# A change to a kernel

A Trainium2 kernel in raw Bass. Each change is traced through the code before it is run; then its result is given, and at the end why.

## The inputs

From the reference program:

~~~python
kernel_name = 'mk_adj_preln_d2_adj_r2_700eb2'
~~~

The reference program's inputs, by name, type and shape:

~~~text
x: float32 [6144, 128]
adj: float32 [6144, 6144]
L0_gnn_u: float32 [6144, 2]
L0_gnn_W1: float32 [128, 128]
L0_gnn_b1: float32 [128]
L0_gnn_W2: float32 [128, 128]
L0_gnn_b2: float32 [128]
L0_gnn_Wg: float32 [256, 128]
L0_gnn_bg: float32 [128]
L0_gnn_Wn: float32 [128, 2]
L0_gnn_bn: float32 [2]
L0_gnn_g_in: float32 [128]
L0_gnn_b_in: float32 [128]
L0_gnn_g_out: float32 [128]
L0_gnn_b_out: float32 [128]
L1_gnn_W: float32 [128, 128]
L1_gnn_b: float32 [128]
L1_gnn_a_s: float32 [128, 1]
L1_gnn_a_r: float32 [128, 1]
~~~

## The kernel

This version passes the check below. Parts that the changes do not touch are left out, as marked.

~~~python
from contextlib import ExitStack
# ... lines 2 to 8 stand in the diff
AX = mybir.AxisListType
P = 128
# ... lines 11 to 17 stand in the diff
class Steps:
    def __init__(self, sem, names):
        self.sem, self.names = sem, list(names)
        assert len(set(self.names)) == len(self.names)
    def at(self, n, name):
        return n * len(self.names) + self.names.index(name) + 1
    def all(self, rounds):
        return rounds * len(self.names)
# ... lines 26 to 29 left out
def per_tile(stat, width):
    return stat.unsqueeze(2).broadcast_to([stat.shape[0], stat.shape[1], width])
def per_column(row, tiles):
    return row.unsqueeze(1).broadcast_to([row.shape[0], tiles, row.shape[1]])
def build(nc, x, adj, u, W1, b1, W2, b2, Wg, bg, Wn, bn, g_in, b_in, g_out, b_out, W, b, a_s, a_r, out):
    N, D = x.shape
    NT = N // P
    GT = 4
    NG = NT // GT
    CW = 1024
    NC = N // CW
    SLOTS0 = 3
    UB = 2
    UC = CW // P // UB
    UG = NC * UC
    PW = GT * P
    PTL = CW // P
    NP = NT // PTL
    HALF = N // 2
    SLOTS1 = 4
    VB = 6
    VU = NT // VB
    NQ = NT // 2
    NI = NT // SLOTS1
    assert D == P and NC % SLOTS0 == 0 and UG % 2 == 0 and NP == NC and VU == 8 and NC * CW == N
    with ExitStack() as ctx:
        def sb(name, shape, dt=F32):
# ... lines 57 to 64 stand in the diff
        r_col = sb("r_col", [P, GT])
        gate = sb("gate", [P, NT])
        ident = sb("ident", [P, P])
        wcat = sb("wcat", [P, 2, 2 * P])
        wn_sb = sb("wn_sb", [P, 2])
        wT = sb("wT", [P, P])
        wraw = sb("wraw", [P, P])
        bcat = sb("bcat", [P, 2 * P])
        rows = sb("rows", [P, 7, P])
        ROW = {n: rows[:, i, :] for i, n in enumerate(("b2", "g_in", "b_in", "g_out", "b_out", "b", "a_s"))}
        ar_row = sb("ar_row", [P, P])
        bn_row = sb("bn_row", [P, 2])
        noise = sb("noise", [P, NT, 2])
        lstat = sb("lstat", [P, 10, PTL])
# ... lines 79 to 111 stand in the diff
        oT = sb("oT", [P, 2 * P])
        x1_in = sb("x1_in", [P, 2, P])
        fin = sb("fin", [P, 2, P])
        psum = ctx.enter_context(nc.psum_tensor("psum", [P, 8 * BANK], F32))
        def bank(i, n=1):
            return psum[:, i * BANK:(i + n) * BANK]
        turning0 = [bank(0, 2), bank(2, 2)]
        acc0 = bank(4)
        ep = [bank(5), bank(6), bank(7)]
        turning1 = [bank(0, 3), bank(3, 3)]
        acc1 = [bank(6)[:, 0:2 * P], bank(7)[:, 0:2 * P]]
        final = [bank(6)[:, 2 * P:4 * P], bank(7)[:, 2 * P:4 * P]]
        carry = nc.dram_tensor("carry", (N, 3 * P), F32, kind="Internal").ap()
        x_mid = nc.dram_tensor("x_mid", (N, D), F32, kind="Internal").ap()
        def by_tile(a):
            return a.rearrange("(t p) d -> p t d", p=P)
        consts_in = sem("consts_in")
# ... lines 129 to 146 stand in the diff
            *(f"gpre{t}" for t in range(GT)), *(f"view2_{t}" for t in range(GT)),
            "gap", "one_plus", "sigmoid", "mixed", "fused", "resid",
            *ln_vector_steps("out"), "normed", "scaled", "shifted", "x_mid",
            *ln_vector_steps("next"), "h1", "H", "Hs", "s", "Hr", "r", "r_wide"])
        epi_act = Steps(sem("epi_act"), ["exp", *ln_scalar_steps("out"), *ln_scalar_steps("next"), "h1T", "r_row"])
        epi_pe = Steps(sem("epi_pe"), ["mix01", "mix23", "turn", "H", "r_row"])
        carry_loaded = sem("carry_loaded")
        x_mid_stored = sem("x_mid_stored")
# ... lines 155 to 168 stand in the diff
        waits_met = sem("waits_met")
        def met(engine):
            engine.sem_inc(waits_met, 1)
        def at_slot(i, s):
            return i + s // SLOTS1, s % SLOTS1
        block = ctx.enter_context(nc.Block())
        @block.sync
        def _(sp):
            def load_piece(n):
                if n >= 2:
                    sp.wait_ge(piece_vec.sem, piece_vec.at(n - 2, "center_x"))
                sp.dma_start(tiles(x8[n % 2], PTL), by_tile(x)[:, n * PTL:(n + 1) * PTL, :]).then_inc(x_loaded[n % 2], 16)
            def store_carry(n):
                sp.wait_ge(piece_vec.sem, piece_vec.at(n, "mix3"))
                sp.dma_start(by_tile(carry)[:, n * PTL:(n + 1) * PTL, :], carry8).then_inc(carry_stored, 16)
# ... lines 184 to 222 left out
            sp.wait_ge(carry_stored, 16 * NP)
# ... lines 224 to 230 left out
            adj_tiles = adj.rearrange("(t p) c -> t p c", p=P)
            def load_half(k, s, c):
                sp.dma_start(slot[s][:, c * HALF:(c + 1) * HALF],
                             adj_tiles[k, :, c * HALF:(c + 1) * HALF]).then_inc(half_full[s][c], 16)
            for s in range(SLOTS1):
                if s == 0:
# ... lines 237 to 246 stand in the diff
                for q in range(2):
                    for c in range(2):
                        sp.wait_ge(probs_turned, (2 * i + q - 2) * VU + (c + 1) * (VU // 2))
                        for s in (2 * q, 2 * q + 1):
                            load_half(SLOTS1 * i + s, s, c)
        @block.gpsimd
        def _(pool):
# ... lines 254 to 257 left out
            pool.wait_ge(x_mid_stored, 16 * NG)
# ... lines 259 to 267 left out
        def _(act):
            def ln_scalar(steps, vec, n, tag, src, dst, stat):
                act.wait_ge(vec.sem, vec.at(n, f"center_{tag}"))
                act.activation(dst, src, ACT.Square).then_inc(steps.sem, 1)
                act.wait_ge(vec.sem, vec.at(n, f"power_{tag}"))
                act.activation(stat[3], stat[2], ACT.Ln, scale=1.0 / D, bias=eps[:, 0:1]).then_inc(steps.sem, 1)
                act.wait_ge(steps.sem, steps.at(n, f"log_{tag}"))
                act.activation(stat[4], stat[3], ACT.Exp, scale=-0.5).then_inc(steps.sem, 1)
            act.preload_act_table_set(TABLES)
            act.wait_ge(noise_vec.sem, noise_vec.at(0, "clipped"))
            act.activation(noise[:], noise[:], ACT.Ln).then_inc(noise_act.sem, 1)
            act.wait_ge(noise_act.sem, noise_act.at(0, "log"))
            act.activation(noise[:], noise[:], ACT.Ln, scale=-1.0, bias=eps[:, 1:2]).then_inc(noise_act.sem, 1)
# ... lines 281 to 289 stand in the diff
                        act.activation(xnT8[:, i * BANK:(i + 1) * BANK], ep[i], ACT.Copy).then_inc(piece_act.sem, 1)
                def exps():
                    act.wait_ge(piece_vec.sem, piece_vec.at(n, "zsub"))
                    act.activation(zbuf[:, 1], zbuf[:, 0], ACT.Exp).then_inc(piece_act.sem, 1)
                return [norms_x, norms_h, copies, exps]
            def evacuate(g, v, first):
                n = g * UG + v
# ... lines 297 to 303 stand in the diff
            estat = [lstat[:, i, 0:GT] for i in range(10)]
            def epi_exp(g):
                act.wait_ge(epi_vec.sem, epi_vec.at(g, f"view2_{GT - 1}"))
                act.activation(fg, fg, ACT.Exp, scale=-1.0).then_inc(epi_act.sem, 1)
            def epi_turn(g):
                act.wait_ge(epi_pe.sem, epi_pe.at(g, "turn"))
                act.activation(h1T, ep[2], ACT.Copy).then_inc(epi_act.sem, 1)
            def epi_r(g):
                act.wait_ge(epi_pe.sem, epi_pe.at(g, "r_row"))
                act.activation(r_row[:, bass.ts(g, PW)], ep[1], ACT.Copy).then_inc(epi_act.sem, 1)
            def epilogue(g):
                return {1: [lambda: epi_exp(g)],
                        5: [lambda: ln_scalar(epi_act, epi_vec, g, "out", dlt, sq, estat)],
                        11: [lambda: ln_scalar(epi_act, epi_vec, g, "next", dlt, sq, estat)],
                        15: [lambda: epi_turn(g)],
                        21: [lambda: epi_r(g)]}
# ... lines 320 to 335 stand in the diff
                        f()
            copy_acc(NG - 1)
# ... lines 338 to 350 stand in the diff
                n = (2 * i + s // 2) * VU + v
# ... lines 352 to 376 stand in the diff
            pe.wait_ge(consts_in, 16 * 16)
            pe.transpose(ep[2][:, P:2 * P], wraw[:], ident[:]).then_inc(wT_turned, 1)
            def piece_turn(n):
                pe.wait_ge(piece_vec.sem, piece_vec.at(n, "xn"))
                for i in range(2):
                    if n >= 1:
                        pe.wait_ge(piece_vec.sem, piece_vec.at(n - 1, f"mix{2 + i}"))
                    for t in range(4):
                        mm = pe.transpose(ep[i][:, t * P:(t + 1) * P], tiles(xn8, PTL)[:, 4 * i + t, :], ident[:])
                    mm.then_inc(piece_pe.sem, 1)
            def piece_logits(n):
                if n == 0:
                    pe.wait_ge(wT_ready, 1)
                pe.wait_ge(piece_act.sem, piece_act.at(n, "xnT1"))
                for t in range(PTL):
                    mm = pe.matmul(ep[2][:, 2 * t:2 * t + 2], xnT8[:, t * P:(t + 1) * P], wn_sb[:], start=True, stop=True)
                mm.then_inc(piece_pe.sem, 1)
            def piece_mix(n):
                for i in range(4):
                    if i >= 2:
                        pe.wait_ge(piece_vec.sem, piece_vec.at(n, f"mix{i - 2}"))
                    for t in range(2):
                        mm = pe.matmul(ep[i % 2][:, t * 2 * P:(t + 1) * 2 * P], xnT8[:, (2 * i + t) * P:(2 * i + t + 1) * P],
                                       wcat[:, 0, :], start=True, stop=True)
                    mm.then_inc(piece_pe.sem, 1)
            def turn(g, v, first):
                n = g * UG + v
                c, w = v // UC, v % UC
                s = c % SLOTS0
# ... lines 406 to 412 stand in the diff
                                          ring[s][:, t, (w * UB + j) * P:(w * UB + j + 1) * P], ident[:])
# ... lines 414 to 427 stand in the diff
                    pe.wait_ge(acc_copied, g + 1)
                    pe.wait_ge(piece_vec.sem, piece_vec.all(NP))
                for t in range(2):
                    mm = pe.matmul(ep[i][:, t * 2 * P:(t + 1) * 2 * P], rawT[:, (2 * i + t) * P:(2 * i + t + 1) * P],
                                   wcat[:, 1, :], start=True, stop=True)
                mm.then_inc(epi_pe.sem, 1)
            def epi_turn(g):
                pe.wait_ge(epi_vec.sem, epi_vec.at(g, "h1"))
                for t in range(GT):
                    mm = pe.transpose(ep[2][:, t * P:(t + 1) * P], h1[:, t * P:(t + 1) * P], ident[:])
                mm.then_inc(epi_pe.sem, 1)
            def epi_h(g):
                pe.wait_ge(epi_act.sem, epi_act.at(g, "h1T"))
                for t in range(GT):
                    mm = pe.matmul(ep[0][:, t * P:(t + 1) * P], h1T[:, t * P:(t + 1) * P], wT[:], start=True, stop=True)
                mm.then_inc(epi_pe.sem, 1)
            def epi_r(g):
                pe.wait_ge(epi_vec.sem, epi_vec.at(g, "r_wide"))
                for t in range(GT):
                    mm = pe.matmul(ep[1][:, t * P:(t + 1) * P], dlt[:, t * P:(t + 1) * P], ident[:], start=True, stop=True)
                mm.then_inc(epi_pe.sem, 1)
            def epilogue(g):
                return {0: [lambda: epi_mix(g, 0), lambda: epi_mix(g, 1)], 14: [lambda: epi_turn(g)],
                        16: [lambda: epi_h(g)], 20: [lambda: epi_r(g)]}
            piece_turn(0)
# ... lines 453 to 464 stand in the diff
                    turn(g, v, False)
                    if v == 0:
                        gather(g - 1, UG - 1, False)
                    else:
                        gather(g, v - 1, False)
                    for f in todo.get(v - 1, []):
# ... lines 471 to 475 left out
            def turn1(q, qs, v, first):
# ... lines 477 to 479 left out
                if not (first and v < 2):
                    pe.wait_ge(probT_ready[v % 2], q * (VU // 2) + v // 2)
                for j in range(VB):
                    for t in range(2):
                        mm = pe.transpose(turning1[v % 2][:, (2 * j + t) * P:(2 * j + t + 1) * P],
                                          slot[2 * qs + t][:, (v * VB + j) * P:(v * VB + j + 1) * P], ident[:])
                mm.then_inc(probs_turned, 1)
            def gather1(q, qs, v):
                pe.wait_ge(probT_ready[v % 2], q * (VU // 2) + v // 2 + 1)
                for j in range(VB):
                    blk = v * VB + j
                    mm = pe.matmul(acc1[qs], feats[:, blk, :], probT[v % 2][:, j * 2 * P:(j + 1) * 2 * P],
# ... lines 492 to 498 stand in the diff
            def pair(q, qs, first):
                for v in range(VU):
                    turn1(q, qs, v, first)
                    if v == 0 and not first:
                        gather1(q - 1, 1 - qs, VU - 1)
                    if v >= 1:
# ... lines 505 to 507 left out
            pe.wait_ge(epi_vec.sem, epi_vec.all(NG))
            pe.wait_ge(epi_act.sem, epi_act.all(NG))
# ... lines 510 to 517 left out
        def _(vec):
            def ln_vector(steps, acts, n, tag, src, center, sq_, stat, tl, ready=None):
                ssum, nmean, power, _, seed, var, s2, s2v, fix, rstd = stat
                def done(name):
                    vec.wait_ge(steps.sem, steps.at(n, name))
                vec.tensor_reduce(ssum, src, AX.X, ALU.add).then_inc(steps.sem, 1)
                done(f"sum_{tag}")
                vec.tensor_scalar(nmean, ssum, -1.0 / D, None, ALU.mult).then_inc(steps.sem, 1)
                done(f"mean_{tag}")
                vec.tensor_tensor(tiles(center, tl), src, per_tile(nmean, D), ALU.add).then_inc(steps.sem, 1)
                vec.wait_ge(acts.sem, acts.at(n, f"square_{tag}"))
                vec.tensor_reduce(power, tiles(sq_, tl), AX.X, ALU.add).then_inc(steps.sem, 1)
                done(f"power_{tag}")
                vec.tensor_scalar(var, power, 1.0 / D, LN_EPS, ALU.mult, ALU.add).then_inc(steps.sem, 1)
                vec.wait_ge(acts.sem, acts.at(n, f"seed_{tag}"))
                vec.tensor_tensor(s2, seed, seed, ALU.mult).then_inc(steps.sem, 1)
                done(f"seed2_{tag}")
                vec.tensor_tensor(s2v, s2, var, ALU.mult).then_inc(steps.sem, 1)
                done(f"seed2var_{tag}")
                vec.tensor_scalar(fix, s2v, -0.5, 1.5, ALU.mult, ALU.add).then_inc(steps.sem, 1)
# ... lines 538 to 566 stand in the diff
                if n == 0:
# ... lines 568 to 573 stand in the diff
                vec.tensor_tensor(z, ep[2][:, 0:2 * PTL].rearrange("p (t k) -> p t k", k=2),
                                  noise[:, n * PTL:(n + 1) * PTL, :], ALU.add).then_inc(ps.sem, 1)
                done("z")
                vec.tensor_tensor(zmax, z[:, :, 0], z[:, :, 1], ALU.max).then_inc(ps.sem, 1)
                done("zmax")
                vec.tensor_tensor(z, z, per_tile(zmax, 2), ALU.subtract).then_inc(ps.sem, 1)
                vec.wait_ge(piece_act.sem, piece_act.at(n, "exp"))
                vec.tensor_tensor(esum, e[:, :, 0], e[:, :, 1], ALU.add).then_inc(ps.sem, 1)
                done("esum")
                vec.reciprocal(erec, esum).then_inc(ps.sem, 1)
                done("erec")
                vec.tensor_tensor(p1, e[:, :, 1], erec, ALU.mult).then_inc(ps.sem, 1)
                vec.tensor_tensor(hard, z[:, :, 1], z[:, :, 0], ALU.is_gt).then_inc(ps.sem, 1)
                done("hard")
                vec.tensor_tensor(ysum, hard, p1, ALU.add).then_inc(ps.sem, 1)
# ... lines 589 to 605 stand in the diff
            def epi_view2(g):
                es = epi_vec
                vec.wait_ge(carry_loaded, 32 * (g + 1))
                for t in range(GT):
                    if t % 2 == 0:
                        vec.wait_ge(epi_pe.sem, epi_pe.at(g, ("mix01", "mix23")[t // 2]))
                    ps = ep[t // 2][:, (t % 2) * 2 * P:(t % 2) * 2 * P + P]
                    vec.scalar_tensor_tensor(tiles(fg)[:, t, :], ps, gate[:, bass.ds(g * GT + t, 1)],
                                             carry_in[:, t, 0:P], ALU.mult, ALU.add).then_inc(es.sem, 1)
                for t in range(GT):
                    ps = ep[t // 2][:, (t % 2) * 2 * P + P:(t % 2 + 1) * 2 * P]
                    vec.scalar_tensor_tensor(tiles(v2)[:, t, :], ps, gate[:, bass.ds(g * GT + t, 1)],
                                             ROW["b2"], ALU.mult, ALU.add).then_inc(es.sem, 1)
            def epi_fuse(g):
                es = epi_vec
                def done(name):
                    vec.wait_ge(es.sem, es.at(g, name))
# ... lines 623 to 630 left out
            def epi_resid(g):
                es = epi_vec
                def done(name):
                    vec.wait_ge(es.sem, es.at(g, name))
# ... lines 635 to 641 left out
            def epi_x_mid(g):
                es = epi_vec
                def done(name):
                    vec.wait_ge(es.sem, es.at(g, name))
                vec.tensor_tensor(tiles(y), tiles(dlt), per_tile(estat[9], D), ALU.mult).then_inc(es.sem, 1)
                done("normed")
                vec.tensor_tensor(tiles(y), tiles(y), per_column(ROW["g_out"], GT), ALU.mult).then_inc(es.sem, 1)
                done("scaled")
                vec.tensor_tensor(tiles(y), tiles(y), per_column(ROW["b_out"], GT), ALU.add).then_inc(es.sem, 1)
                done("shifted")
                vec.tensor_tensor(y, y, x_in, ALU.add).then_inc(es.sem, 1)
                done("x_mid")
            def epi_norm_next(g):
                es = epi_vec
                ln_vector(es, epi_act, g, "next", tiles(y), dlt, sq, estat, GT)
                vec.scalar_tensor_tensor(tiles(h1), tiles(dlt), 0.0, per_tile(estat[9], D),
                                         ALU.max, ALU.mult).then_inc(es.sem, 1)
            def epi_heads(g):
                es = epi_vec
# ... lines 661 to 666 stand in the diff
                vec.tensor_tensor(tiles(fg), H, per_column(ROW["a_s"], GT), ALU.mult).then_inc(es.sem, 1)
                done("Hs")
                vec.tensor_reduce(s_col[:, bass.ts(g, GT)], tiles(fg), AX.X, ALU.add).then_inc(es.sem, 1)
                vec.tensor_tensor(tiles(v2), H, per_column(ar_row[:], GT), ALU.mult).then_inc(es.sem, 1)
                done("Hr")
# ... lines 672 to 686 stand in the diff
            epi_fuse(NG - 1)
            epi_resid(NG - 1)
            epi_norm_out(NG - 1)
            epi_x_mid(NG - 1)
            epi_norm_next(NG - 1)
            epi_heads(NG - 1)
            def score(i, s, c, first):
# ... lines 694 to 717 stand in the diff
                vec.tensor_reduce(rinv[:], sums[:, 2 * qs:2 * qs + 2, :], AX.X, ALU.add).then_inc(fv.sem, 1)
                vec.wait_ge(fv.sem, fv.at(q, "total"))
                vec.reciprocal(rinv[:], rinv[:]).then_inc(fv.sem, 1)
                vec.wait_ge(fv.sem, fv.at(q, "rinv"))
                vec.wait_ge(fin_turned, q + 1)
                vec.wait_ge(xm_loaded, 16 * (q + 1))
                vec.tensor_tensor(fin[:], tiles(final[qs], 2), per_tile(rinv[:], P), ALU.mult).then_inc(fv.sem, 1)
                vec.wait_ge(fv.sem, fv.at(q, "scaled"))
                vec.tensor_tensor(fin[:], fin[:], x1_in[:], ALU.add).then_inc(fv.sem, 1)
            def step(i, s, first):
# ... lines 728 to 749 stand in the diff
        'L1_gnn_W', 'L1_gnn_b', 'L1_gnn_a_s', 'L1_gnn_a_r']
def kernel(**inputs):
    import numpy as _np
    import concourse.bacc as _bacc
    from concourse import mybir as _mybir
# ... lines 755 to 765 left out
~~~

## The check

Each version is built for the chip and then run in the instruction-level simulator with its race detector on. The run must end, and the outputs must be finite and agree with the reference within bounds. A version can fail by a data race, a semaphore race, a deadlock, NaN or inf, wrong values, a read of memory that it has not written, or a refusal by the build. The simulator fills memory that was never written with NaN and refuses most reads of bytes that still belong to an earlier tile.

## Change 1, to the kernel above

~~~diff
--- before.py
+++ after.py
@@ -2,7 +2,7 @@
 import concourse.bass as bass
 from concourse import mybir
 F32 = mybir.dt.float32
-BF16 = mybir.dt.bfloat16
+F32R = mybir.dt.float32r
 U8 = mybir.dt.uint8
 ALU = mybir.AluOpType
 ACT = mybir.ActivationFunctionType
@@ -11,7 +11,8 @@
 BANK = 512
 U_FLOOR = 1e-10
 LN_EPS = 1e-5
-NEG = -9000000000000000.0
+UNIT = 2.0 ** -53
+STEEP = -3.0e38
 LOWEST = -3.0e38
 SLOPE = 0.2
 TABLES = "natural_log_exp_and_others"
@@ -57,8 +58,6 @@
             return ctx.enter_context(nc.sbuf_tensor(name, shape, dt))
         def sem(name):
             return ctx.enter_context(nc.semaphore(name))
-        stage = sb("stage", [P, SLOTS1 * N])
-        work = sb("work", [P, 11264])
         feats = sb("feats", [P, NT, D])
         r_row = sb("r_row", [P, N])
         s_col = sb("s_col", [P, NT])
@@ -79,33 +78,35 @@
         zbuf = sb("zbuf", [P, 2, PTL, 2])
         zstat = sb("zstat", [P, 6, PTL])
         eps = sb("eps", [P, 2])
-        ring = [stage[:, s * GT * CW:(s + 1) * GT * CW].rearrange("p (t c) -> p t c", t=GT) for s in range(SLOTS0)]
-        xg0 = SLOTS0 * GT * CW
-        gated = stage[:, xg0:xg0 + NT * D].rearrange("p (t d) -> p t d", t=NT)
-        e0 = xg0 + NT * D
-        carry_in = stage[:, e0:e0 + GT * 3 * P].rearrange("p (t d) -> p t d", t=GT)
-        e0 += GT * 3 * P
-        def epi(i):
-            return stage[:, e0 + i * PW:e0 + (i + 1) * PW]
+        ones = sb("ones", [P, 1])
         def tiles(a, n=GT):
             return a.rearrange("p (t d) -> p t d", t=n)
-        x_in, rawT, fg, v2, dlt, y, sq, h1, h1T = (epi(i) for i in range(9))
-        assert e0 + 9 * PW <= SLOTS1 * N
-        turned = [work[:, i * UB * PW:(i + 1) * UB * PW] for i in range(2)]
-        w0 = 2 * UB * PW
-        PX = PTL * D
-        def piece(i, n=1):
-            return work[:, w0 + i * PX:w0 + (i + n) * PX]
-        x8 = [piece(0), piece(1)]
-        c8, sq8, xn8, xnT8 = piece(2), piece(3), piece(4), piece(5)
-        carry8 = piece(6, 3).rearrange("p (t d) -> p t d", t=PTL)
-        assert w0 + 9 * PX <= 11264
+        with ExitStack() as l0:
+            def sb0(name, shape, dt=F32):
+                return l0.enter_context(nc.sbuf_tensor(name, shape, dt))
+            ring_mem = sb0("ring_mem", [P, SLOTS0 * GT * CW])
+            ring = [ring_mem[:, s * GT * CW:(s + 1) * GT * CW].rearrange("p (t c) -> p t c", t=GT)
+                    for s in range(SLOTS0)]
+            gated_hi = sb0("gated_hi", [P, NT, D], F32R)
+            gated_lo = sb0("gated_lo", [P, NT, D], F32R)
+            turned_hi = [sb0(f"turned_hi{i}", [P, UB * PW], F32R) for i in range(2)]
+            turned_lo = [sb0(f"turned_lo{i}", [P, UB * PW], F32R) for i in range(2)]
+            PX = PTL * D
+            scratch = sb0("scratch", [P, 7 * PX])
+        x8 = [scratch[:, i * PX:(i + 1) * PX] for i in range(2)]
+        xn8, sq8 = (scratch[:, i * PX:(i + 1) * PX] for i in (2, 3))
+        xnT8 = sq8
+        carry8 = tiles(scratch[:, 4 * PX:7 * PX], PTL)
+        carry_in = tiles(scratch[:, 0:GT * 3 * P])
+        e0 = GT * 3 * P
+        x_in, rawT, fg, v2, dlt, y, sq, h1, h1T = (scratch[:, e0 + i * PW:e0 + (i + 1) * PW] for i in range(9))
+        assert e0 + 9 * PW <= 7 * PX
+        stage = sb("stage", [P, SLOTS1 * N])
         slot = [stage[:, s * N:(s + 1) * N] for s in range(SLOTS1)]
-        mbias = [work[:, i * HALF // 2:(i + 1) * HALF // 2].bitcast(BF16) for i in range(2)]
-        p0 = HALF
-        probT = [work[:, p0 + i * VB * 2 * P:p0 + (i + 1) * VB * 2 * P] for i in range(2)]
-        assert p0 + 4 * VB * P <= 11264
+        probT = [sb(f"probT{i}", [P, VB * 2 * P]) for i in range(2)]
+        mask = [sb(f"mask{i}", [P, HALF], U8) for i in range(2)]
         maxes = sb("maxes", [P, 2])
+        top = sb("top", [P, 1])
         negmax = sb("negmax", [P, SLOTS1])
         sums = sb("sums", [P, SLOTS1, 2])
         rinv = sb("rinv", [P, 2])
@@ -129,18 +130,20 @@
         noise_in = sem("noise_in")
         x_loaded = [sem("x_loaded0"), sem("x_loaded1")]
         ident_ready = sem("ident_ready")
-        noise_vec = Steps(sem("noise_vec"), ["eps_log", "eps_ln", "clipped", "bias"])
+        noise_vec = Steps(sem("noise_vec"), ["eps_log", "eps_ln", "one", "clipped", "bias"])
         noise_act = Steps(sem("noise_act"), ["log", "loglog"])
+        attend_ready = sem("attend_ready")
         wT_turned, wT_ready = sem("wT_turned"), sem("wT_ready")
         piece_vec = Steps(sem("piece_vec"), [
             *ln_vector_steps("x"), "h", *ln_vector_steps("h"), "normed", "scaled", "xn",
-            "z", "zmax", "zsub", "esum", "erec", "p1", "hard", "y", "gate", "gated", "mix0", "mix1", "mix2", "mix3"])
+            "z", "zmax", "zsub", "esum", "erec", "p1", "hard", "y", "gate", "gated", "hi", "lo", "mix0", "mix1", "mix2", "mix3"])
         piece_act = Steps(sem("piece_act"), [*ln_scalar_steps("x"), *ln_scalar_steps("h"), "xnT0", "xnT1", "exp"])
         piece_pe = Steps(sem("piece_pe"), ["turn0", "turn1", "logits", "mix0", "mix1", "mix2", "mix3"])
         carry_stored = sem("carry_stored")
         chunk_full = [sem(f"chunk_full{s}") for s in range(SLOTS0)]
         blocks_turned = sem("blocks_turned")
-        turned_ready = [sem("turned_ready0"), sem("turned_ready1")]
+        lo_ready = [sem("lo_ready0"), sem("lo_ready1")]
+        hi_ready = [sem("hi_ready0"), sem("hi_ready1")]
         unit_summed = sem("unit_summed")
         acc_copied = sem("acc_copied")
         epi_vec = Steps(sem("epi_vec"), [
@@ -155,14 +158,15 @@
         half_full = [[sem(f"half_full{s}_{c}") for c in range(2)] for s in range(SLOTS1)]
         leaky_ready = sem("leaky_ready")
         mask_ready = sem("mask_ready")
+        sums_copied = sem("sums_copied")
         product_ready = sem("product_ready")
         half_max = sem("half_max")
-        max_ready = sem("max_ready")
+        top_ready, max_ready = sem("top_ready"), sem("max_ready")
         exp_done = sem("exp_done")
         probs_turned = sem("probs_turned")
         probT_ready = [sem("probT_ready0"), sem("probT_ready1")]
         probs_summed = sem("probs_summed")
-        fin_vec = Steps(sem("fin_vec"), ["oT", "total", "rinv", "scaled", "out"])
+        fin_vec = Steps(sem("fin_vec"), ["total", "rinv", "scaled", "out"])
         fin_turned = sem("fin_turned")
         xm_loaded = sem("xm_loaded")
         out_stored = sem("out_stored")
@@ -237,10 +241,6 @@
                     sp.wait_ge(blocks_turned, NG * UG)
                 if s == 2:
                     sp.wait_ge(unit_summed, NG * UG)
-                    sp.wait_ge(epi_vec.sem, epi_vec.all(NG))
-                    sp.wait_ge(epi_act.sem, epi_act.all(NG))
-                    sp.wait_ge(epi_pe.sem, epi_pe.all(NG))
-                    sp.wait_ge(x_mid_stored, 16 * NG)
                 for c in range(2):
                     load_half(s, s, c)
             with sp.Fori(1, NI) as i:
@@ -281,9 +281,9 @@
             def piece_steps(n):
                 st = [lstat[:, i, :] for i in range(10)]
                 def norms_x():
-                    ln_scalar(piece_act, piece_vec, n, "x", c8, sq8, st)
+                    ln_scalar(piece_act, piece_vec, n, "x", xn8, sq8, st)
                 def norms_h():
-                    ln_scalar(piece_act, piece_vec, n, "h", c8, sq8, st)
+                    ln_scalar(piece_act, piece_vec, n, "h", xn8, sq8, st)
                 def copies():
                     for i in range(2):
                         act.wait_ge(piece_pe.sem, piece_pe.at(n, f"turn{i}"))
@@ -297,7 +297,7 @@
                 act.wait_ge(blocks_turned, n + 1)
                 if not (first and v < 2):
                     act.wait_ge(unit_summed, n - 1)
-                act.activation(turned[v % 2], turning0[v % 2], ACT.Copy).then_inc(turned_ready[v % 2], 1)
+                act.activation(turned_hi[v % 2][:], turning0[v % 2], ACT.Copy).then_inc(hi_ready[v % 2], 1)
             def copy_acc(g):
                 act.wait_ge(unit_summed, (g + 1) * UG)
                 act.activation(rawT, acc0, ACT.Copy).then_inc(acc_copied, 1)
@@ -320,16 +320,16 @@
             for f in piece_steps(0):
                 f()
             for c in range(NC):
-                nxt = piece_steps(c + 1) if c + 1 < NP else []
+                norms_x, norms_h, copies, exps_z = piece_steps(min(c + 1, NP - 1))
+                between = [[norms_x], [norms_h], [copies, exps_z], []] if c + 1 < NP else [[]] * UC
                 for w in range(UC):
-                    if w < len(nxt):
-                        nxt[w]()
                     evacuate(0, c * UC + w, True)
+                    for f in between[w]:
+                        f()
             with act.Fori(1, NG) as g:
                 todo = epilogue(g - 1)
                 for v in range(UG):
-                    if v % 2 == 0:
-                        evacuate(g, v, False)
+                    evacuate(g, v, False)
                     if v == 0:
                         copy_acc(g - 1)
                     for f in todo.get(v, []):
@@ -338,13 +338,20 @@
             for fs in epilogue(NG - 1).values():
                 for f in fs:
                     f()
+            def masks(i, s, c, first=False):
+                i, s = at_slot(i, s)
+                act.wait_ge(half_full[s][c], 16 * (i + 1))
+                if not first:
+                    act.wait_ge(half_max, 2 * (SLOTS1 * i + s) + c - 1)
+                act.activation(mask[c][:], slot[s][:, c * HALF:(c + 1) * HALF], ACT.Relu,
+                               scale=STEEP, bias=ones[:]).then_inc(mask_ready, 1)
             def exps(i, s, c, first):
                 i, s = at_slot(i, s)
                 act.wait_ge(max_ready, SLOTS1 * i + s + 1)
                 if c == 0 and not first:
                     act.wait_ge(fin_vec.sem, fin_vec.at(2 * i + s // 2 - 2, "total"))
                 half = slot[s][:, c * HALF:(c + 1) * HALF]
-                act.activation(half, half, ACT.Exp, bias=negmax[:, s:s + 1],
+                act.activation(half, half, ACT.Exp, bias=negmax[:, s:s + 1], scale=1.0 / UNIT,
                                accum_out=sums[:, s, c:c + 1]).then_inc(exp_done, 1)
             def evacuate1(i, s, v, first):
                 i, s = at_slot(i, s)
@@ -352,25 +359,42 @@
                 act.wait_ge(probs_turned, n + 1)
                 if not (first and v < 2):
                     act.wait_ge(probs_summed, n - 1)
-                act.activation(probT[v % 2], turning1[v % 2], ACT.Copy).then_inc(probT_ready[v % 2], 1)
-            def step(i, s, start=False, fresh=False):
+                act.activation(probT[v % 2][:], turning1[v % 2], ACT.Copy).then_inc(probT_ready[v % 2], 1)
+            def copy_sums(q, qs):
+                act.wait_ge(probs_summed, VU * (q + 1))
+                if not (isinstance(q, int) and q == 0):
+                    act.wait_ge(fin_turned, q)
+                act.activation(oT[:], acc1[qs], ACT.Copy).then_inc(sums_copied, 1)
+            def step(i, s, start=False, fresh=False, last=False, here=True):
                 quarter = VU // 2 * (s % 2)
                 for c in range(2):
                     if not (start and s == 0):
                         exps(i, s - 1, c, start or fresh)
+                    if c == 0 and here:
+                        masks(i, s, 1, start and s == 0)
+                    if c == 1 and not last:
+                        masks(i, s + 1, 0, False)
                     if not (start and s < 2):
                         for v in (quarter + 2 * c, quarter + 2 * c + 1):
                             evacuate1(i, s - 2, v, start and s == 2)
-            for s in range(1, SLOTS1):
+                            if v == 1 and not start:
+                                j, t = at_slot(i, s - 4)
+                                copy_sums(2 * j + t // 2, t // 2)
+            act.wait_ge(unit_summed, NG * UG)
+            act.wait_ge(epi_vec.sem, epi_vec.all(NG))
+            act.wait_ge(epi_pe.sem, epi_pe.all(NG))
+            masks(0, 0, 0, True)
+            for s in range(SLOTS1):
                 step(0, s, start=True)
             step(1, 0, fresh=True)
             with act.Fori(1, NI - 1) as i:
                 for s in range(1, SLOTS1 + 1):
                     step(*at_slot(i, s))
             for s in range(1, SLOTS1 + 1):
-                step(NI - 1, s) if s < SLOTS1 else step(NI, 0)
+                step(NI - 1, s, last=s >= SLOTS1 - 1, here=s < SLOTS1)
             for v in range(VU // 2, VU):
                 evacuate1(NI - 1, 2, v, False)
+            copy_sums(NQ - 1, 1)
         @block.tensor
         def _(pe):
             pe.wait_ge(ident_ready, 2)
@@ -406,7 +430,7 @@
                 if w == 0:
                     pe.wait_ge(chunk_full[s], 16 * (g * (NC // SLOTS0) + c // SLOTS0 + 1))
                 if not (first and v < 2):
-                    pe.wait_ge(turned_ready[v % 2], g * (UG // 2) + v // 2)
+                    pe.wait_ge(lo_ready[v % 2], g * (UG // 2) + v // 2)
                 for j in range(UB):
                     for t in range(GT):
                         mm = pe.transpose(turning0[v % 2][:, j * PW + t * P:j * PW + (t + 1) * P],
@@ -414,14 +438,19 @@
                 mm.then_inc(blocks_turned, 1)
             def gather(g, v, first):
                 if first and v % UC == 0:
-                    pe.wait_ge(piece_vec.sem, piece_vec.at(v // UC, "gated"))
+                    pe.wait_ge(piece_vec.sem, piece_vec.at(v // UC, "lo"))
                 if v == 0 and not first:
                     pe.wait_ge(acc_copied, g)
-                pe.wait_ge(turned_ready[v % 2], g * (UG // 2) + v // 2 + 1)
+                pe.wait_ge(hi_ready[v % 2], g * (UG // 2) + v // 2 + 1)
                 for j in range(UB):
                     blk = v * UB + j
-                    mm = pe.matmul(acc0, gated[:, blk, :], turned[v % 2][:, j * PW:(j + 1) * PW],
-                                   start=blk == 0, stop=blk == NT - 1)
+                    cols = slice(j * PW, (j + 1) * PW)
+                    pe.matmul(acc0, gated_hi[:, blk, :], turned_hi[v % 2][:, cols], start=blk == 0, stop=False)
+                    pe.matmul(acc0, gated_lo[:, blk, :], turned_hi[v % 2][:, cols], start=False, stop=False)
+                    if j == 0:
+                        pe.wait_ge(lo_ready[v % 2], g * (UG // 2) + v // 2 + 1)
+                    mm = pe.matmul(acc0, gated_hi[:, blk, :], turned_lo[v % 2][:, cols], start=False,
+                                   stop=blk == NT - 1)
                 mm.then_inc(unit_summed, 1)
             def epi_mix(g, i):
                 if i == 0:
@@ -453,12 +482,12 @@
             piece_logits(0)
             piece_mix(0)
             for v in range(UG):
-                c, w = v // UC, v % UC
                 turn(0, v, True)
                 if v >= 1:
                     gather(0, v - 1, True)
-                if c + 1 < NP and w < 3:
-                    (piece_turn, piece_logits, piece_mix)[w](c + 1)
+                if v // UC + 1 < NP:
+                    for f in {2: (piece_turn, piece_logits), 3: (piece_mix,)}.get(v % UC, ()):
+                        f(v // UC + 1)
             with pe.Fori(1, NG) as g:
                 todo = epilogue(g - 1)
                 for v in range(UG):
@@ -492,7 +521,7 @@
                                    start=blk == 0, stop=blk == NT - 1)
                 mm.then_inc(probs_summed, 1)
             def turn_sums(q, qs):
-                pe.wait_ge(fin_vec.sem, fin_vec.at(q, "oT"))
+                pe.wait_ge(sums_copied, q + 1)
                 for t in range(2):
                     mm = pe.transpose(final[qs][:, t * P:(t + 1) * P], oT[:, t * P:(t + 1) * P], ident[:])
                 mm.then_inc(fin_turned, 1)
@@ -538,29 +567,37 @@
                 done(f"fix_{tag}")
                 vec.tensor_tensor(rstd, seed, fix, ALU.mult).then_inc(steps.sem, 1)
                 done(f"rstd_{tag}")
+            vec.wait_ge(consts_in, 16 * 16)
+            vec.tensor_scalar(ROW["a_s"], ROW["a_s"], UNIT, None, ALU.mult).then_inc(attend_ready, 1)
+            vec.tensor_scalar(ar_row[:], ar_row[:], UNIT, None, ALU.mult).then_inc(attend_ready, 1)
             vec.memset(eps[:, 0:1], LN_EPS).then_inc(noise_vec.sem, 1)
             vec.memset(eps[:, 1:2], U_FLOOR).then_inc(noise_vec.sem, 1)
+            vec.memset(ones[:], 1.0).then_inc(noise_vec.sem, 1)
             vec.wait_ge(noise_in, 32)
             vec.tensor_scalar(noise[:], noise[:], U_FLOOR, 1.0, ALU.max, ALU.min).then_inc(noise_vec.sem, 1)
             vec.wait_ge(noise_act.sem, noise_act.at(0, "loglog"))
             vec.tensor_tensor(noise[:], per_column(bn_row[:], NT), noise[:], ALU.subtract).then_inc(noise_vec.sem, 1)
-            def do_piece(n):
-                ps = piece_vec
-                st = [lstat[:, i, :] for i in range(10)]
+            ps = piece_vec
+            pstat = [lstat[:, i, :] for i in range(10)]
+            def piece_done(n):
                 def done(name):
                     vec.wait_ge(ps.sem, ps.at(n, name))
+                return done
+            def piece_h(n):
+                st = pstat
                 vec.wait_ge(x_loaded[n % 2], 16 * (n // 2 + 1))
-                ln_vector(ps, piece_act, n, "x", tiles(x8[n % 2], PTL), c8, sq8, st, PTL)
+                ln_vector(ps, piece_act, n, "x", tiles(x8[n % 2], PTL), xn8, sq8, st, PTL)
                 if n >= 1:
                     vec.wait_ge(carry_stored, 16 * n)
                 h8 = carry8[:, :, 2 * P:3 * P]
-                vec.scalar_tensor_tensor(h8, tiles(c8, PTL), 0.0, per_tile(st[9], D), ALU.max, ALU.mult).then_inc(ps.sem, 1)
+                vec.scalar_tensor_tensor(h8, tiles(xn8, PTL), 0.0, per_tile(st[9], D), ALU.max, ALU.mult).then_inc(ps.sem, 1)
+            def piece_xn(n):
+                st, done = pstat, piece_done(n)
+                h8 = carry8[:, :, 2 * P:3 * P]
                 done("h")
-                ln_vector(ps, piece_act, n, "h", h8, c8, sq8, st, PTL)
-                vec.tensor_tensor(tiles(xn8, PTL), tiles(c8, PTL), per_tile(st[9], D), ALU.mult).then_inc(ps.sem, 1)
+                ln_vector(ps, piece_act, n, "h", h8, xn8, sq8, st, PTL)
+                vec.tensor_tensor(tiles(xn8, PTL), tiles(xn8, PTL), per_tile(st[9], D), ALU.mult).then_inc(ps.sem, 1)
                 done("normed")
-                if n == 0:
-                    vec.wait_ge(consts_in, 16 * 16)
                 vec.tensor_tensor(tiles(xn8, PTL), tiles(xn8, PTL), per_column(ROW["g_in"], PTL), ALU.mult).then_inc(ps.sem, 1)
                 done("scaled")
                 vec.tensor_tensor(tiles(xn8, PTL), tiles(xn8, PTL), per_column(ROW["b_in"], PTL), ALU.add).then_inc(ps.sem, 1)
@@ -568,6 +605,8 @@
                     vec.wait_ge(wT_turned, 1)
                     vec.tensor_copy(wT[:], ep[2][:, P:2 * P]).then_inc(wT_ready, 1)
                     vec.wait_ge(noise_vec.sem, noise_vec.at(0, "bias"))
+            def piece_gate(n):
+                done = piece_done(n)
                 z, e = zbuf[:, 0], zbuf[:, 1]
                 zmax, esum, erec, p1, hard, ysum = (zstat[:, i, :] for i in range(6))
                 vec.wait_ge(piece_pe.sem, piece_pe.at(n, "logits"))
@@ -589,17 +628,24 @@
                 done("y")
                 vec.tensor_tensor(gate[:, n * PTL:(n + 1) * PTL], ysum, p1, ALU.subtract).then_inc(ps.sem, 1)
                 done("gate")
-                vec.tensor_tensor(gated[:, n * PTL:(n + 1) * PTL, :], tiles(xn8, PTL),
-                                  per_tile(gate[:, n * PTL:(n + 1) * PTL], D), ALU.mult).then_inc(ps.sem, 1)
+                here = slice(n * PTL, (n + 1) * PTL)
+                vec.wait_ge(piece_pe.sem, piece_pe.at(n, "turn1"))
+                vec.tensor_tensor(tiles(xn8, PTL), tiles(xn8, PTL), per_tile(gate[:, here], D), ALU.mult).then_inc(ps.sem, 1)
+                done("gated")
+                vec.tensor_copy(gated_hi[:, here, :], tiles(xn8, PTL)).then_inc(ps.sem, 1)
+                done("hi")
+                vec.tensor_tensor(gated_lo[:, here, :], tiles(xn8, PTL), gated_hi[:, here, :].bitcast(F32),
+                                  ALU.subtract).then_inc(ps.sem, 1)
+            def piece_mix(n):
                 for i in range(4):
                     vec.wait_ge(piece_pe.sem, piece_pe.at(n, f"mix{i}"))
                     vec.tensor_tensor(carry8[:, 2 * i:2 * i + 2, 0:2 * P], tiles(ep[i % 2], 2),
                                       per_column(bcat[:], 2), ALU.add).then_inc(ps.sem, 1)
-            def evacuate(g, v):
-                n = g * UG + v
-                vec.wait_ge(blocks_turned, n + 1)
-                vec.wait_ge(unit_summed, n - 1)
-                vec.tensor_copy(turned[v % 2], turning0[v % 2]).then_inc(turned_ready[v % 2], 1)
+            piece_parts = [piece_h, piece_xn, piece_gate, piece_mix]
+            def evacuate(g, v, first):
+                vec.wait_ge(hi_ready[v % 2], g * (UG // 2) + v // 2 + 1)
+                vec.tensor_tensor(turned_lo[v % 2][:], turning0[v % 2], turned_hi[v % 2][:].bitcast(F32),
+                                  ALU.subtract).then_inc(lo_ready[v % 2], 1)
             estat = [lstat[:, i, 0:GT] for i in range(10)]
             v1 = carry_in[:, :, P:2 * P]
             hres = carry_in[:, :, 2 * P:3 * P]
@@ -661,6 +707,7 @@
                 def done(name):
                     vec.wait_ge(es.sem, es.at(g, name))
                 H = feats[:, bass.ts(g, GT), :]
+                vec.wait_ge(attend_ready, 2)
                 vec.wait_ge(epi_pe.sem, epi_pe.at(g, "H"))
                 vec.tensor_tensor(H, tiles(ep[0]), per_column(ROW["b"], GT), ALU.add).then_inc(es.sem, 1)
                 done("H")
@@ -672,15 +719,19 @@
                 vec.tensor_reduce(r_col[:], tiles(v2), AX.X, ALU.add).then_inc(es.sem, 1)
                 done("r")
                 vec.tensor_copy(tiles(dlt), per_tile(r_col[:], P)).then_inc(es.sem, 1)
-            for n in range(NP):
-                do_piece(n)
+            for part in piece_parts:
+                part(0)
+            for c in range(NC):
+                for w in range(UC):
+                    evacuate(0, c * UC + w, True)
+                    if c + 1 < NP:
+                        piece_parts[w](c + 1)
             with vec.Fori(1, NG) as g:
                 h = g - 1
                 todo = {2: [epi_view2], 4: [epi_fuse], 6: [epi_resid, epi_norm_out], 10: [epi_x_mid],
                         12: [epi_norm_next], 18: [epi_heads]}
                 for v in range(UG):
-                    if v % 2 == 1:
-                        evacuate(g, v)
+                    evacuate(g, v, False)
                     for f in todo.get(v, ()):
                         f(h)
             epi_view2(NG - 1)
@@ -694,24 +745,20 @@
                 half = slot[s][:, c * HALF:(c + 1) * HALF]
                 n = 2 * (SLOTS1 * i + s) + c
                 vec.wait_ge(half_full[s][c], 16 * (i + 1))
-                if not first:
-                    vec.wait_ge(half_max, n - 1)
-                vec.tensor_scalar(mbias[c], half, 0.0, NEG, ALU.is_le, ALU.mult).then_inc(mask_ready, 1)
+                vec.wait_ge(mask_ready, n + 1)
                 vec.scalar_tensor_tensor(half, r_row[:, c * HALF:(c + 1) * HALF], s_col[:, bass.ds(SLOTS1 * i + s, 1)],
                                          half, ALU.add, ALU.mult).then_inc(product_ready, 1)
-                vec.wait_ge(mask_ready, n + 1)
                 vec.wait_ge(product_ready, n + 1)
                 vec.scalar_tensor_tensor(half, half, SLOPE, half, ALU.mult, ALU.max).then_inc(leaky_ready, 1)
                 vec.wait_ge(leaky_ready, n + 1)
                 met(vec)
-                vec.tensor_tensor_reduce(half, half, mbias[c], 1.0, LOWEST, ALU.add, ALU.max,
+                vec.tensor_tensor_reduce(half, half, mask[c][:], 1.0, LOWEST, ALU.subtract, ALU.max,
                                          maxes[:, c:c + 1]).then_inc(half_max, 1)
             def row_max(i, s):
                 vec.wait_ge(half_max, 2 * (SLOTS1 * i + s) + 2)
-                vec.tensor_reduce(negmax[:, s:s + 1], maxes[:], AX.X, ALU.max, negate=True).then_inc(max_ready, 1)
-            def copy_sums(q, qs):
-                vec.wait_ge(probs_summed, VU * (q + 1))
-                vec.tensor_copy(oT[:], acc1[qs]).then_inc(fin_vec.sem, 1)
+                vec.tensor_reduce(top[:], maxes[:], AX.X, ALU.max).then_inc(top_ready, 1)
+                vec.wait_ge(top_ready, SLOTS1 * i + s + 1)
+                vec.tensor_scalar(negmax[:, s:s + 1], top[:], -1.0 / UNIT, None, ALU.mult).then_inc(max_ready, 1)
             def finish(q, qs):
                 fv = fin_vec
                 vec.wait_ge(exp_done, 4 * (q + 1))
@@ -728,22 +775,18 @@
                 q = 2 * i + s // 2 - 2
                 ends = s % 2 == 0 and not first
                 score(i, s, 0, first and s == 0)
-                if ends:
-                    copy_sums(q, s // 2)
                 score(i, s, 1, first and s == 0)
                 if ends:
                     finish(q, s // 2)
                 row_max(i, s)
             vec.wait_ge(epi_act.sem, epi_act.at(NG - 1, "r_row"))
             vec.wait_ge(epi_vec.sem, epi_vec.all(NG))
-            vec.wait_ge(unit_summed, NG * UG)
             for s in range(SLOTS1):
                 step(0, s, True)
             with vec.Fori(1, NI) as i:
                 for s in range(SLOTS1):
                     step(i, s, False)
             for q in (NQ - 2, NQ - 1):
-                copy_sums(q, q % 2)
                 finish(q, q % 2)
 _INS = ['x', 'adj', 'L0_gnn_u', 'L0_gnn_W1', 'L0_gnn_b1', 'L0_gnn_W2', 'L0_gnn_b2', 'L0_gnn_Wg', 'L0_gnn_bg',
         'L0_gnn_Wn', 'L0_gnn_bn', 'L0_gnn_g_in', 'L0_gnn_b_in', 'L0_gnn_g_out', 'L0_gnn_b_out',
~~~

### Trace

1. Hunks in diff order.
 - Constants: `BF16` and `NEG` go; `F32R`, `UNIT`, `STEEP` come.
 - Memory: `work` goes. An inner `ExitStack` holds `ring_mem`, `gated_hi/lo`, `turned_hi/lo`, `scratch`; after it `stage`, `probT`, `mask`, `top` are allocated. `xnT8` becomes `sq8`, and `c8` becomes `xn8`.
 - Semaphores: `one`, `attend_ready`, `hi`/`lo`, `hi_ready`/`lo_ready`, `sums_copied`, `top_ready`; `oT` leaves `fin_vec`.
 - SP: four waits before slot 2 are removed.
 - ScalarE: evacuates every unit to `turned_hi`, interleaves pieces, and makes masks, scaled exps and `copy_sums`.
 - TensorE: three F32R matmuls per block, `lo_ready` waits, and pieces moved to w = 2 and 3.
 - VectorE: scaled attention rows, pieces split into four parts, and `turned_lo` for every unit including inside the `Fori`; layer 1 takes masks from ScalarE.

2. Sizes. `VU == 8` gives NT = 48, N = 6144, NC = NP = 6, NG = 12, UC = 4, UG = 24, HALF = 3072. The inner stack holds ring 48 KiB, hi 24, lo 24, turned 16 and scratch 28, so 140 KiB. The removed `stage` 96 plus `work` 44 is also 140. The later group is 96 + 12 + 6 KiB plus small rows, about 117.1 KiB. The tensors before it total about 59308 bytes, so the peak is about 202668 bytes against roughly 208 KiB. Space closes.

3. Do the reused bytes have owners at the layer boundary? With stack placement, slots 0 and 1 cover the ring, and SP waits `blocks_turned, NG * UG`. Slots 2 and 3 cover `gated_hi` and `gated_lo`, whose last readers are matmuls, and `sp.wait_ge(unit_summed, NG * UG)` stands before them. The four removed waits protected epilogue tiles, which now sit in `scratch` outside `stage`. `probT` and `mask[0]` lie on `turned_*`; `mask[1]` and the small rows lie on `carry_in`. ScalarE waits `unit_summed` and `epi_vec.all(NG)` before `masks(0, 0, 0, True)`. This closes.

4. Piece aliases. Does Square of piece n overwrite `xnT8` while TensorE reads piece n-1? Square waits `center_x` of n. VectorE issues that after `piece_mix(n-1)`, which waits `piece_pe` `mix3`. Closed. Does the in-place "gated" write hit an `xn8` that TensorE is still transposing? `vec.wait_ge(piece_pe.sem, piece_pe.at(n, "turn1"))` stands before it. Closed. The step names `gated, hi, lo, mix0..3` match the order of increments.

5. F32R operands. `gated_hi` is made by `tensor_copy`, `gated_lo` by a subtraction, `turned_hi` by ScalarE and `turned_lo` by VectorE, each into an F32R tensor. The output is 512 fp32 columns in bank 4, one bank. Only the first matmul of block 0 has `start`, and no other group uses bank 4 then, so the has_written bits accumulate as the Trainium skill's page on PSUM requires. The Trainium skill does not give the exact rounding of this dtype; the lo terms recover most of it.

6. First chunks, g = 0. For piece 1 in chunk 0, VectorE does ev0, h, ev1, xn, ev2, gate, ev3, mix. ScalarE does ev0, norms_x, ev1, norms_h, ev2, copies and exps, ev3. TensorE does turn 2, gather 1, piece_turn, logits, then turn 3, gather 2, piece_mix.
 - `turn(0, 2)` needs `lo_ready[0] >= 1`, supplied by ev0.
 - ScalarE ev2 needs `blocks_turned >= 3` and `unit_summed >= 1`, supplied by turn 2 and gather 0.
 - VectorE's gate needs logits, which need `xnT1` after ScalarE's ev2; nothing there waits on the gate.
 - ev3 needs turn 3, which needs lo of unit 1.
 The same holds through piece 5 in chunk 4, and chunk 5 has no piece. The first round runs through.

7. `Fori`, g = 1. Before it, each parity has 12 increments of `hi_ready` and of `lo_ready`. ScalarE's body is `evacuate(g, v, False)`, then `copy_acc` at v = 0, then `for f in todo.get(v, [])`. Its table is unchanged: `{1: [lambda: epi_exp(g)], 5: ..., 11: ..., 15: ..., 21: ...}`. VectorE's body is `evacuate(g, v, False)` and then its own table: `{2: [epi_view2], 4: [epi_fuse], 6: [epi_resid, epi_norm_out], ...}`.
 - v = 0: ScalarE raises `hi_ready[0]` to 13, and VectorE raises `lo_ready[0]` to 13. TensorE runs gather(0, 23), ScalarE copies `acc0`, and `acc_copied` is 1.
 - v = 1: ScalarE raises `hi_ready[1]` to 13, and VectorE raises `lo_ready[1]` to 13.

8. Can ScalarE leave v = 1? It enters `epi_exp(0)`, whose first line is `act.wait_ge(epi_vec.sem, epi_vec.at(g, f"view2_{GT - 1}"))`. That is value 8 with g = 0: four `gpre` and four `view2` steps. Only `epi_view2` makes those increments, and VectorE has it under key 2.

9. Can VectorE reach key 2? At v = 2 it first runs `evacuate(1, 2, False)`, whose wait is `hi_ready[v % 2]` at `g * (UG // 2) + v // 2 + 1` = 12 + 1 + 1 = 14. The semaphore stands at 13. The 14th increment comes from ScalarE's `turned_hi[0]` copy at v = 2, which is behind `epi_exp(0)` on ScalarE. ScalarE waits for VectorE's `view2_3`, and VectorE waits for ScalarE's unit 2. The cycle is closed.

10. Could another path break it? No other instruction increments `hi_ready[0]`, and `epi_vec` is incremented only by VectorE's epilogue. ScalarE's queue is strict FIFO by the Trainium skill's page on TensorE, so the later copy cannot pass the wait. Before the change VectorE took only odd units (`if v % 2 == 1: evacuate(g, v)`), so at v = 2 nothing preceded `epi_view2`. The new unconditional `evacuate` put the dependency there. The same shape recurs at ScalarE v = 5 (`center_out`) against VectorE v = 6, and at 11 against 12.

11. The rest, briefly. In layer 1 `masks` runs one half ahead, and its reuse wait `half_max` is 2·row + c − 1; the half two earlier on the same buffer has index one below that count, which fits. `copy_sums` waits for `fin_turned` before it overwrites `oT`. Scaling by `UNIT` is undone by `1.0 / UNIT` in the exp and in `negmax`, and `bias=ones` against `STEEP` gives a mask of 1 or 0 for non-negative adjacency entries. None of this is reached.

12. Ranking: the cycle between ScalarE at v = 1 and VectorE at v = 2 in the first trip of layer 0's `Fori` holds on every schedule. No earlier race, unwritten read or refusal was found in the printed lines. The forecast is a hang.

Verdict before the run: it deadlocks (chance of passing: 4 in 100).

### Result

The version deadlocked.

~~~text
DeadlockException: Deadlock detected!
simulate(): machine quiescent with 19 timeline(s) still parked — deadlock:
  Core 0: ACT waits for DVE, DVE waits for ACT.
  The program has branches, so an instruction said to be still to come may never run.
  Core 0: ACT is stuck at I-524 (Activation, kernel.py:307): epi_vec (Sem124) is 0 and must be >= 8. DVE I-3492 (TensorScalarPtr, kernel.py:659) would add 1, but comes 4 instructions after I-3481, where DVE is stuck; 85 more instructions would add to it.
  Core 0: DVE is stu
~~~

## Trying a fix

Steps 8 to 10 found this: ACT's I-524 is `epi_exp`, needing `epi_vec` 8 while it is 0; DVE, stuck at I-3481, is the unit-2 `evacuate` four instructions before I-3492. Moving VectorE's keys 2, 6 and 12 to ScalarE's 1, 5 and 11 mends all three pairings.

~~~diff
--- before.py
+++ after.py
@@ -729,6 +729,6 @@
             with vec.Fori(1, NG) as g:
                 h = g - 1
-                todo = {2: [epi_view2], 4: [epi_fuse], 6: [epi_resid, epi_norm_out], 10: [epi_x_mid],
-                        12: [epi_norm_next], 18: [epi_heads]}
+                todo = {1: [epi_view2], 4: [epi_fuse], 5: [epi_resid, epi_norm_out], 10: [epi_x_mid],
+                        11: [epi_norm_next], 18: [epi_heads]}
                 for v in range(UG):
                     evacuate(g, v, False)
~~~

At keys 1, 5 and 11 both engines have finished that unit's halves, so neither needs a later copy; VectorE's order of epilogue parts and every count stay. Key 1 needs only `mix01` and `mix23`, issued after `gather` of unit 0. SP's left-out waits and layer 1, which has not run, are the risk: mask aliases, the turn of `turn_sums` against ScalarE's `copy_sums`, and the F32R bounds. Their printed counts close, so a pass is likelier than not. Chance of passing: 77 in 100.

The patched version passed the check.

The run confirms that the three moved keys together remove the deadlock; none was tried alone, and no chip ran the patched version. It cures the fault, gives up no part of the change, and only places the four functions under those three keys one unit earlier, before the next unit's `turned_lo` copy. By the same reading, moving ScalarE's entries to keys 2, 6 and 12 instead would also do; that was not run. "Key 1 needs only `mix01` and `mix23`" is false: `epi_view2` first has `vec.wait_ge(carry_loaded, 32 * (g + 1))`. The instructions that raise `carry_loaded` are in left-out lines, so that this wait is met at key 1 rests on the run.

## Why change 1 failed

The rule is that an engine has to emit unit v before it waits for work that its consumer does only after consuming unit v; it follows from in-order queues and the printed waits. Before the change VectorE evacuated only odd units, from `blocks_turned` and `unit_summed`, so it reached the parts under keys 2, 6 and 12 without needing ScalarE's copies of units 2, 6 and 12.

A chip would hang too (not run): the Trainium skill's page on debugging hangs lists an unsatisfiable set of waits as a cause.

The trace in hindsight. Steps 8 and 9 decided it, and their counts hold. Step 10's repeats at 5 against 6 and 11 against 12 follow from the code; the patched version has neither, since VectorE's keys became 5 and 11. That `center_out` is made under key 6 rests on the left-out body of `epi_norm_out`.

A detail of step 3 is false. It says "`mask[1]` and the small rows lie on `carry_in`". `mask[1]` spans 111 to 114 KiB from the group's start and `turned_*` ends at 112, so its first 1 KiB lies on `turned_lo[1]`. The wait `unit_summed, NG * UG` covers that part as well.

Step 6's "nothing there waits on the gate" holds only for the chain up to the logits. ScalarE's `exps` waits for `zsub`, which `piece_gate` makes, and it stands before ScalarE's copy of unit 3. This still closes, because `piece_gate` makes `zsub` before it waits for `exp`, and needs no copy of unit 3.

The patched version's pass supports the closures in steps 2 to 6 and 11 in the simulator only.

To carry over. When one engine's per-unit work starts to wait on another engine's per-unit output, lay both loops' epilogue tables side by side. Check that the producer emits unit v before it waits on anything the consumer does only after consuming unit v.
